# A change to a kernel

A Trainium2 kernel in raw Bass for eight cores. Each change is traced through the code before it is run; then its result is given, and at the end why.

## The inputs

The reference program's inputs, by name, type and shape, before any split over the cores:

~~~text
x: float32 [8, 128, 256]
ctx_2048: float32 [8, 128, 256]
mask_BxS2_bk0: bool [8, 128]
g_xattn: float32 [2]
g_ffn: float32 [2]
L0_ffn_gate_w: float32 [256, 8]
L0_ffn_gate_b: float32 [8]
L0_ffn_w1: float32 [8, 256, 1024]
L0_ffn_b1: float32 [8, 1024]
L0_ffn_w2: float32 [8, 1024, 256]
L0_ffn_b2: float32 [8, 256]
L1_ffn_gate_w: float32 [64, 256]
L1_ffn_experts_w1: float32 [64, 176, 256]
L1_ffn_experts_w2: float32 [64, 256, 176]
L1_ffn_shared_gate_up: float32 [704, 256]
L1_ffn_shared_down: float32 [256, 352]
~~~

## The kernel

This version passes the check below.

~~~python
import math
import concourse.bass as bass
from concourse import mybir
from contextlib import ExitStack
F32 = mybir.dt.float32
F32R = mybir.dt.float32r
U8 = mybir.dt.uint8
ALU = mybir.AluOpType
ACT = mybir.ActivationFunctionType
AX_X = mybir.AxisListType.X
CORES = 8
P = 128
B, S, D = 8, 128, 256
KD = D // P
E0, F0, TOP0 = 8, 1024, 2
E1, I1, TOP1, SH1 = 64, 176, 6, 352
EPS = 1e-5
NEG = -1e30
LEAST_MAX, LEAST_SUM = -1e29, 1e-30
UNIT = 512
CHUNKS = UNIT // P
PER_EXPERT0 = F0 // UNIT
FIRST1 = E0 * PER_EXPERT0
UNITS = FIRST1 + E1 * I1 // UNIT
UP, DOWN = KD * UNIT, CHUNKS * D
REP = P // E1
SH_CHUNKS = -(-SH1 // P)
SH_PAD = SH_CHUNKS * P
SH_UP, SH_DOWN = KD * 2 * SH_PAD, SH_CHUNKS * D
UP_SLOTS, DOWN_SLOTS, SPLIT_SLOTS, HID_SLOTS = 14, 10, 6, 3
X_T, CTX_T, X, MASK = 0, D, 2 * D, 3 * D
CTX, GATE0, GATE1 = MASK + S // 4, MASK + S // 4 + D, MASK + S // 4 + D + KD * E0
GATE_B = GATE1 + KD * E1
B1 = GATE_B + E0
GAINS = B1 + FIRST1 * CHUNKS
PACK = GAINS + 4
WARM_START, WARM_SCORE0, WARM_SOFTMAX0, WARM_NORM1, WARM_NORM2, WARM_NORM3 = 7, 2, 6, 10, 9, 6
ROUTE_STEP, TURN_STEP, B2_STEP = 1, 3, 4
LEAD = 2
def split_in(v):
    last = FIRST1 if v < FIRST1 else UNITS
    return range(1 if v == 0 else v + LEAD, min(v + LEAD + 1, last))
def place(v):
    return v if v < FIRST1 else v + 1
SHARED_PLACE = FIRST1
def ups_through(v):
    return v + 1 if v < FIRST1 else v + 3
def flamingo_kernel(nc, pack, b2, w_up, w_down, w_sh_up, w_sh_down, out):
    with ExitStack() as stack:
        def sb(name, shape, dt=F32):
            return stack.enter_context(nc.sbuf_tensor(name, shape, dt))
        def sem(name):
            return stack.enter_context(nc.semaphore(name))
        packed = sb("packed", [P, PACK])
        x_in_t = packed[:, X_T:CTX_T].rearrange("p (k s) -> p k s", k=KD)
        ctx_t = packed[:, CTX_T:X].rearrange("p (k m) -> p k m", k=KD)
        mask_sb = packed[:, MASK:CTX].bitcast(U8)
        ctx_tg = sb("ctx_tg", [P, KD, S])
        ctx_sb = packed[:, CTX:GATE0]
        gate_sb = [packed[:, GATE0:GATE1].rearrange("p (k e) -> p k e", k=KD),
                   packed[:, GATE1:GATE_B].rearrange("p (k e) -> p k e", k=KD)]
        gate_b = packed[:, GATE_B:B1]
        gains = packed[:, GAINS:PACK]
        b2_sb = sb("b2_sb", [E0, D])
        xs = packed[:, X:MASK]
        xn = sb("xn", [P, D])
        xc_t = sb("xc_t", [P, KD, S])
        xt = sb("xt", [P, KD, S])
        tanh_g = sb("tanh_g", [P, 4])
        ident = sb("ident", [P, P])
        mean_of = sb("mean_of", [P, P])
        minus_half = sb("minus_half", [P, 1])
        stats = sb("stats", [P, 9])
        mean_var = sb("mean_var", [P, 2])
        rstd = sb("rstd", [P, 1])
        masked = sb("masked", [P, S])
        zeros = sb("zeros", [P, P])
        probs = sb("probs", [P, S])
        probs_t = sb("probs_t", [P, S])
        score_scale = sb("score_scale", [P, 1])
        minus_scale = sb("minus_scale", [P, 1])
        row_max = sb("row_max", [P, 1])
        neg_max = sb("neg_max", [P, 1])
        row_sum = sb("row_sum", [P, 1])
        row_inv = sb("row_inv", [P, 1])
        row_gain = sb("row_gain", [P, 1])
        valid = sb("valid", [P, 1])
        score1 = sb("score1", [P, KD, D])
        logits = sb("logits", [P, E0])
        shifted = sb("shifted", [P, E0])
        base_e = sb("base_e", [P, E0])
        pext = [sb("pext0", [P, E0 + 8 - TOP0]), sb("pext1", [P, E1 + 8 - TOP1])]
        prep = [sb("prep0", [P, E0 + 8 - TOP0]), sb("prep1", [P, E1 + 8 - TOP1])]
        chosen = sb("chosen", [P, E1])
        top8 = sb("top8", [P, 8])
        comb0 = sb("comb0", [P, E0])
        comb0_t = sb("comb0_t", [E0, S])
        comb1 = sb("comb1", [P, E1, REP])
        comb1_t = sb("comb1_t", [P, S])
        up_sb = sb("up_sb", [P, UP_SLOTS, KD, UNIT])
        down_sb = sb("down_sb", [P, DOWN_SLOTS, DOWN])
        split = sb("split", [P, SPLIT_SLOTS, 2, DOWN], F32R)
        sh_up_sb = sb("sh_up_sb", [P, KD, 2 * SH_PAD])
        sh_down_sb = sb("sh_down_sb", [P, SH_DOWN])
        sh_split = sb("sh_split", [P, 2, SH_DOWN], F32R)
        act_sb = sb("act_sb", [P, 2, CHUNKS, S])
        hid = sb("hid", [P, 2, CHUNKS, S])
        hid_hi = sb("hid_hi", [P, HID_SLOTS, CHUNKS, S], F32R)
        hid_lo = sb("hid_lo", [P, HID_SLOTS, CHUNKS, S], F32R)
        def bank(name):
            return stack.enter_context(nc.psum_tensor(name, [P, 512], F32))
        ps_up = [bank(f"ps_up{i}") for i in range(3)]
        ps_o = [bank(f"ps_o{i}") for i in range(2)]
        ps_a, ps_b, ps_m = bank("ps_a"), bank("ps_b"), bank("ps_m")
        ps_turn = [ps_a, ps_b]
        first_in, second_in, third_in, b2_in, sh_up_in, sh_down_in, stored = (
            sem(n) for n in ("first_in", "second_in", "third_in", "b2_in", "sh_up_in", "sh_down_in", "stored"))
        up_in = [sem(f"up_in{s}") for s in range(UP_SLOTS)]
        down_in = [sem(f"down_in{s}") for s in range(DOWN_SLOTS)]
        const_ready, zeros_ready, vec, gains_ready = (sem(n) for n in ("const_ready", "zeros_ready", "vec", "gains_ready"))
        mean_done, xc_ready, var_ready, rstd_ready, xn_ready, xn_turned, xt_ready = (
            sem(n) for n in ("mean_done", "xc_ready", "var_ready", "rstd_ready", "xn_ready", "xn_turned", "xt_ready"))
        score0_done, max_ready, probs_ready, probs_turned, probs_t_ready, read0_done = (
            sem(n) for n in ("score0_done", "max_ready", "probs_ready", "probs_turned", "probs_t_ready", "read0_done"))
        score1_done, score1_ready, read1_done = (sem(n) for n in ("score1_done", "score1_ready", "read1_done"))
        logits_done, shifted_ready, expo_ready = (sem(n) for n in ("logits_done", "shifted_ready", "expo_ready"))
        comb_ready, comb_turned, comb0_t_ready, comb1_t_ready, b2_done = (
            sem(n) for n in ("comb_ready", "comb_turned", "comb0_t_ready", "comb1_t_ready", "b2_done"))
        w_hi, w_lo, sh_hi, sh_lo = (sem(n) for n in ("w_hi", "w_lo", "sh_hi", "sh_lo"))
        up_done, act_done, scaled, hid_hi_done, hid_lo_done, down_done, added = (
            sem(n) for n in ("up_done", "act_done", "scaled", "hid_hi_done", "hid_lo_done", "down_done", "added"))
        ctx_tg_ready, x_saved, x_final = sem("ctx_tg_ready"), sem("x_saved"), sem("x_final")
        block = stack.enter_context(nc.Block())
        @block.sync
        def _(sp):
            def load_unit(v):
                if v >= UP_SLOTS:
                    sp.wait_ge(up_done, ups_through(v - UP_SLOTS))
                sp.dma_start(up_sb[:, v % UP_SLOTS].rearrange("p k f -> p (k f)"), w_up[v]
                             ).then_inc(up_in[v % UP_SLOTS], 16)
                if v >= DOWN_SLOTS:
                    sp.wait_ge(w_lo, v - DOWN_SLOTS + 1)
                sp.dma_start(down_sb[:, v % DOWN_SLOTS], w_down[v]).then_inc(down_in[v % DOWN_SLOTS], 16)
            sp.dma_start(packed[:, 0:X], pack[:, 0:X]).then_inc(first_in, 16)
            sp.dma_start(packed[:, CTX:PACK], pack[:, CTX:PACK]).then_inc(third_in, 16)
            for v in range(FIRST1):
                load_unit(v)
            sp.dma_start(sh_up_sb[:].rearrange("p k f -> p (k f)"), w_sh_up).then_inc(sh_up_in, 16)
            sp.dma_start(sh_down_sb[:], w_sh_down).then_inc(sh_down_in, 16)
            for v in range(FIRST1, UNITS):
                load_unit(v)
            sp.wait_ge(x_final, 1)
            sp.dma_start(out, xs).then_inc(stored, 16)
            sp.wait_ge(stored, 16)
        @block.gpsimd
        def _(pool):
            def root(n):
                pool.wait_ge(var_ready, n + 1)
                pool.tensor_tensor(rstd[:], mean_var[:, 1:2], minus_half[:], ALU.pow).then_inc(rstd_ready, 1)
            pool.memset(ident[:], 0.0).then_inc(const_ready, 1)
            pool.wait_ge(const_ready, 1)
            pool.affine_select(out=ident[:], in_=ident[:], compare_op=ALU.not_equal, fill=1.0, base=0,
                               pattern=[[-1, P]], channel_multiplier=1).then_inc(const_ready, 1)
            pool.memset(mean_of[:], 1.0 / D).then_inc(const_ready, 1)
            pool.memset(minus_half[:], -0.5).then_inc(const_ready, 1)
            pool.memset(base_e[:], math.e).then_inc(const_ready, 1)
            pool.wait_ge(const_ready, 5)
            root(0)
            root(1)
            pool.wait_ge(shifted_ready, 1)
            pool.tensor_tensor(pext[0][:, 0:E0], base_e[:], shifted[:], ALU.pow).then_inc(expo_ready, 1)
            root(2)
            root(3)
        @block.tensor
        def _(pe):
            def keep_warm(times):
                for _ in range(times):
                    nc.tensor.matmul(ps_up[2][:, 0:P], zeros[:], zeros[:], start=True, stop=True)
            def turn_norm(n):
                pe.wait_ge(xn_ready, n)
                for k in range(KD):
                    nc.tensor.transpose(ps_turn[k][:, 0:S], xn[:, k * P:(k + 1) * P], ident[:]).then_inc(xn_turned, 1)
            def free_bank(task):
                if task - 3 == SHARED_PLACE + 1:
                    pe.wait_ge(scaled, 1)
                elif task >= 3:
                    pe.wait_ge(act_done, task - 2 if task - 3 <= SHARED_PLACE else task - 3)
                return ps_up[task % 3]
            def up(v):
                task = ups_through(v) - 1
                dst = free_bank(task)
                pe.wait_ge(up_in[v % UP_SLOTS], 16 * (v // UP_SLOTS + 1))
                for c in range(CHUNKS):
                    for k in range(KD):
                        m = nc.tensor.matmul(dst[:, c * S:(c + 1) * S], up_sb[:, v % UP_SLOTS, k, c * P:(c + 1) * P],
                                             xt[:, k, :], start=k == 0, stop=k == KD - 1)
                m.then_inc(up_done, 1)
            def up_shared_part(part):
                pe.wait_ge(sh_up_in, 16)
                dst = free_bank(SHARED_PLACE + part)
                for c in range(SH_CHUNKS):
                    for k in range(KD):
                        first = part * SH_PAD + c * P
                        m = nc.tensor.matmul(dst[:, c * S:(c + 1) * S], sh_up_sb[:, k, first:first + P],
                                             xt[:, k, :], start=k == 0, stop=k == KD - 1)
                m.then_inc(up_done, 1)
            def down_together(at, v, dst, start, stop):
                pe.wait_ge(w_lo, v + 1)
                pe.wait_ge(hid_lo_done, at + 1)
                weights = split[:, v % SPLIT_SLOTS]
                for c in range(CHUNKS):
                    hi, lo = hid_hi[:, at % HID_SLOTS, c, :], hid_lo[:, at % HID_SLOTS, c, :]
                    cols = slice(c * D, (c + 1) * D)
                    nc.tensor.matmul(dst, hi, weights[:, 0, cols], start=start and c == 0, stop=False)
                    nc.tensor.matmul(dst, hi, weights[:, 1, cols], start=False, stop=False)
                    m = nc.tensor.matmul(dst, lo, weights[:, 0, cols], start=False, stop=stop and c == CHUNKS - 1)
                m.then_inc(down_done, 1)
            def multiply_down(at, chunks, weights, dst, start, stop):
                pe.wait_ge(hid_lo_done, at + 1)
                for c in range(chunks):
                    hi, lo = hid_hi[:, at % HID_SLOTS, c, :], hid_lo[:, at % HID_SLOTS, c, :]
                    cols = slice(c * D, (c + 1) * D)
                    nc.tensor.matmul(dst[:].rearrange("p (h d) -> p h d", h=2), hi, weights[:, :, cols],
                                     start=start and c == 0, stop=False)
                    m = nc.tensor.matmul(dst[:, D:2 * D], lo, weights[:, 0, cols], start=False,
                                         stop=stop and c == chunks - 1)
                m.then_inc(down_done, 1)
            def down0(v):
                expert, part = divmod(v, PER_EXPERT0)
                if part == 0 and expert >= 2:
                    pe.wait_ge(added, expert - 1)
                down_together(v, v, ps_o[expert % 2][:, 0:D], part == 0, part == PER_EXPERT0 - 1)
            def down_shared():
                pe.wait_ge(sh_lo, 1)
                multiply_down(SHARED_PLACE, SH_CHUNKS, sh_split[:], ps_o[0], True, False)
            def down1(v):
                pe.wait_ge(w_lo, v + 1)
                multiply_down(place(v), CHUNKS, split[:, v % SPLIT_SLOTS], ps_o[0], False, v == UNITS - 2)
            def gate(layer):
                dst = (ps_m[:, 0:E0], ps_o[1][:, D:D + E1])[layer]
                for k in range(KD):
                    m = nc.tensor.matmul(dst, xt[:, k, :], gate_sb[layer][:, k, :], start=k == 0,
                                         stop=k == KD - 1)
                m.then_inc(logits_done, 1)
            pe.wait_ge(zeros_ready, 1)
            keep_warm(WARM_START)
            pe.wait_ge(const_ready, 3)
            pe.wait_ge(first_in, 16)
            for k in range(KD):
                m = nc.tensor.matmul(ps_a[:, 0:S], mean_of[:], x_in_t[:, k, :], start=k == 0, stop=k == KD - 1)
            m.then_inc(mean_done, 1)
            keep_warm(WARM_SCORE0)
            pe.wait_ge(xc_ready, 1)
            for k in range(KD):
                m = nc.tensor.matmul(ps_o[0][:, 0:S], xc_t[:, k, :], ctx_t[:, k, :], start=k == 0, stop=k == KD - 1)
            m.then_inc(score0_done, 1)
            keep_warm(WARM_SOFTMAX0)
            pe.wait_ge(probs_ready, 1)
            nc.tensor.transpose(ps_b[:, 0:S], probs[:], ident[:]).then_inc(probs_turned, 1)
            pe.wait_ge(third_in, 16)
            pe.wait_ge(probs_t_ready, 1)
            nc.tensor.matmul(ps_o[1][:, 0:D], probs_t[:], ctx_sb, start=True, stop=True).then_inc(read0_done, 1)
            keep_warm(WARM_NORM1)
            turn_norm(1)
            pe.wait_ge(xt_ready, KD)
            up(0)
            gate(0)
            up(1)
            for v in range(2, FIRST1):
                up(v)
                down0(v - 2)
                if v == TURN_STEP:
                    pe.wait_ge(comb_ready, 1)
                    nc.tensor.transpose(ps_m[0:E0, 0:S], comb0[:], ident[:]).then_inc(comb_turned, 1)
                if v == B2_STEP:
                    pe.wait_ge(b2_in, 16)
                    pe.wait_ge(comb0_t_ready, 1)
                    nc.tensor.matmul(ps_a[:, 0:D], comb0_t[:], b2_sb[:], start=True, stop=True).then_inc(b2_done, 1)
            down0(FIRST1 - 2)
            down0(FIRST1 - 1)
            keep_warm(WARM_NORM2)
            pe.wait_ge(xn_ready, 2)
            for k in range(KD):
                nc.tensor.matmul(ps_turn[k][:, 0:D], xn[:, k * P:(k + 1) * P], ctx_sb, start=True, stop=True
                                 ).then_inc(score1_done, 1)
            nc.tensor.matmul(ps_m[:, 0:D], ident[:], xs, start=True, stop=False)
            pe.wait_ge(ctx_tg_ready, 1)
            for k in range(KD):
                pe.wait_ge(score1_ready, k + 1)
                m = nc.tensor.matmul(ps_m[:, 0:D], ctx_tg[:, k, :], score1[:, k, :], start=False, stop=k == KD - 1)
            m.then_inc(read1_done, 1)
            keep_warm(WARM_NORM3)
            turn_norm(3)
            pe.wait_ge(xt_ready, 2 * KD)
            up_shared_part(0)
            gate(1)
            up_shared_part(1)
            up(FIRST1)
            pe.wait_ge(comb_ready, 2)
            nc.tensor.transpose(ps_a[:, 0:S], comb1[:].rearrange("p e r -> p (e r)"), ident[:]
                                ).then_inc(comb_turned, 1)
            up(FIRST1 + 1)
            down_shared()
            for v in range(FIRST1 + 2, UNITS):
                up(v)
                down1(v - 2)
            down1(UNITS - 2)
            down_together(place(UNITS - 1), UNITS - 1, ps_o[1][:, 0:D], True, True)
        @block.scalar
        def _(act):
            def upper_weights(v):
                act.wait_ge(down_in[v % DOWN_SLOTS], 16 * (v // DOWN_SLOTS + 1))
                if v >= SPLIT_SLOTS:
                    act.wait_ge(down_done, place(v - SPLIT_SLOTS) + 1)
                nc.scalar.activation(split[:, v % SPLIT_SLOTS, 0, :], down_sb[:, v % DOWN_SLOTS, :], ACT.Copy
                                     ).then_inc(w_hi, 1)
            def upper_shared():
                act.wait_ge(sh_down_in, 16)
                nc.scalar.activation(sh_split[:, 0, :], sh_down_sb[:], ACT.Copy).then_inc(sh_hi, 1)
            def upper_hidden(at, chunks):
                act.wait_ge(scaled, at - SHARED_PLACE + 1)
                act.wait_ge(down_done, at - HID_SLOTS + 1)
                nc.scalar.activation(hid_hi[:, at % HID_SLOTS, 0:chunks, :], hid[:, at % 2, 0:chunks, :], ACT.Copy
                                     ).then_inc(hid_hi_done, 1)
            def gelu(v):
                act.wait_ge(up_done, ups_through(v))
                if v >= 2:
                    act.wait_ge(hid_lo_done, v - 1)
                for c in range(CHUNKS):
                    col = B1 + v * CHUNKS + c
                    m = nc.scalar.activation(hid[:, v % 2, c, :], ps_up[v % 3][:, c * S:(c + 1) * S],
                                             ACT.Gelu_apprx_tanh, bias=packed[:, col:col + 1])
                m.then_inc(act_done, 1)
            def silu(at, task, chunks):
                act.wait_ge(up_done, task + 1)
                if at >= SHARED_PLACE + 2:
                    act.wait_ge(scaled, at - SHARED_PLACE - 1)
                nc.scalar.activation(act_sb[:, at % 2, 0:chunks, :].rearrange("p c s -> p (c s)"),
                                     ps_up[task % 3][:, 0:chunks * S], ACT.Silu).then_inc(act_done, 1)
            def turned_half(n):
                act.wait_ge(xn_turned, KD * n + 1)
                nc.scalar.activation(xt[:, 0, :], ps_turn[0][:, 0:S], ACT.Copy).then_inc(xt_ready, 1)
            act.dma_start(packed[:, X:CTX], pack[:, X:CTX]).then_inc(second_in, 16)
            act.dma_start(b2_sb[:], b2).then_inc(b2_in, 16)
            nc.scalar.preload_act_table(ACT.Exp)
            act.wait_ge(third_in, 16)
            nc.scalar.activation(tanh_g[:], gains, ACT.Tanh).then_inc(gains_ready, 1)
            act.wait_ge(max_ready, 1)
            nc.scalar.activation(probs[:], masked[:], ACT.Exp, bias=neg_max[:], scale=score_scale[:],
                                 accum_out=row_sum[:]).then_inc(probs_ready, 1)
            act.wait_ge(probs_turned, 1)
            nc.scalar.activation(probs_t[:], ps_b[:, 0:S], ACT.Copy).then_inc(probs_t_ready, 1)
            nc.scalar.preload_act_table(ACT.Gelu_apprx_tanh)
            upper_weights(0)
            turned_half(0)
            for v in range(FIRST1):
                gelu(v)
                for u in split_in(v):
                    upper_weights(u)
                if v == TURN_STEP:
                    act.wait_ge(comb_turned, 1)
                    nc.scalar.activation(comb0_t[:], ps_m[0:E0, 0:S], ACT.Copy).then_inc(comb0_t_ready, 1)
            nc.scalar.preload_act_table(ACT.Sigmoid)
            upper_shared()
            for u in range(FIRST1, FIRST1 + LEAD):
                upper_weights(u)
            for k in range(KD):
                act.wait_ge(score1_done, k + 1)
                nc.scalar.activation(score1[:, k, :], ps_turn[k][:, 0:D], ACT.Sigmoid, scale=float(S) ** -0.5
                                     ).then_inc(score1_ready, 1)
            nc.scalar.preload_act_table(ACT.Exp)
            turned_half(1)
            act.wait_ge(xn_ready, 3)
            nc.scalar.activation(xs, ps_m[:, 0:D], ACT.Copy).then_inc(x_saved, 1)
            act.wait_ge(shifted_ready, 2)
            nc.scalar.activation(pext[1][:, 0:E1], ps_o[1][:, D:D + E1], ACT.Exp, bias=neg_max[:]).then_inc(expo_ready, 1)
            nc.scalar.preload_act_table(ACT.Silu)
            silu(SHARED_PLACE, SHARED_PLACE, SH_CHUNKS)
            upper_hidden(SHARED_PLACE, SH_CHUNKS)
            for v in range(FIRST1, UNITS):
                silu(place(v), ups_through(v) - 1, CHUNKS)
                for u in split_in(v):
                    upper_weights(u)
                upper_hidden(place(v), CHUNKS)
        @block.vector
        def _(dve):
            count = [0]
            def link(ins):
                count[0] += 1
                ins.then_inc(vec, 1)
                dve.wait_ge(vec, count[0])
            def count_in(ins):
                count[0] += 1
                ins.then_inc(vec, 1)
            def statistics(x):
                link(nc.vector.bn_stats(stats[:, 0:6], x))
                nc.vector.bn_aggr(mean_var[:], stats[:]).then_inc(var_ready, 1)
            def normalize(n, x):
                statistics(x)
                dve.wait_ge(rstd_ready, n + 1)
                nc.vector.tensor_scalar(xn[:], x, mean_var[:, 0:1], rstd[:], ALU.subtract, ALU.mult
                                        ).then_inc(xn_ready, 1)
            def turned_half(n):
                dve.wait_ge(xn_turned, KD * n + KD)
                nc.vector.tensor_copy(xt[:, 1, :], ps_turn[1][:, 0:S]).then_inc(xt_ready, 1)
            def lower_weights(v):
                dve.wait_ge(w_hi, v + 1)
                slot = v % SPLIT_SLOTS
                nc.vector.tensor_tensor(split[:, slot, 1, :], down_sb[:, v % DOWN_SLOTS, :],
                                        split[:, slot, 0, :].bitcast(F32), ALU.subtract).then_inc(w_lo, 1)
            def lower_shared():
                dve.wait_ge(sh_hi, 1)
                nc.vector.tensor_tensor(sh_split[:, 1, :], sh_down_sb[:], sh_split[:, 0, :].bitcast(F32),
                                        ALU.subtract).then_inc(sh_lo, 1)
            def lower_hidden(at, chunks):
                slot = at % HID_SLOTS
                nc.vector.tensor_tensor(hid_lo[:, slot, 0:chunks, :], hid[:, at % 2, 0:chunks, :],
                                        hid_hi[:, slot, 0:chunks, :].bitcast(F32), ALU.subtract
                                        ).then_inc(hid_lo_done, 1)
            def split_hidden0(v):
                dve.wait_ge(act_done, v + 1)
                if v >= HID_SLOTS:
                    dve.wait_ge(down_done, v - HID_SLOTS + 1)
                link(nc.vector.tensor_copy(hid_hi[:, v % HID_SLOTS], hid[:, v % 2]))
                lower_hidden(v, CHUNKS)
            def shift0():
                dve.wait_ge(logits_done, 1)
                link(nc.vector.tensor_tensor(logits[:], ps_m[:, 0:E0], gate_b, ALU.add))
                link(nc.vector.tensor_reduce(row_max[:], logits[:], AX_X, ALU.max))
                nc.vector.tensor_scalar(shifted[:], logits[:], row_max[:], None, ALU.subtract
                                        ).then_inc(shifted_ready, 1)
            def shift1():
                dve.wait_ge(logits_done, 2)
                link(nc.vector.tensor_reduce(row_max[:], ps_o[1][:, D:D + E1], AX_X, ALU.max))
                nc.vector.tensor_scalar(neg_max[:], row_max[:], -1.0, None, ALU.mult).then_inc(shifted_ready, 1)
            def choose(layer):
                n, top = ((E0, TOP0), (E1, TOP1))[layer]
                dve.wait_ge(expo_ready, layer + 1)
                link(nc.vector.max(top8[:], pext[layer][:]))
                count_in(nc.vector.tensor_reduce(row_sum[:], top8[:, 0:top], AX_X, ALU.add))
                link(nc.vector.memset(top8[:, top:8], -1.0))
                count_in(nc.vector.match_replace(prep[layer][:], top8[:], pext[layer][:], 0.0))
                link(nc.vector.reciprocal(row_inv[:], row_sum[:]))
                if layer == 0:
                    count_in(nc.vector.tensor_tensor(row_inv[:], row_inv[:], tanh_g[:, 2:3], ALU.mult))
                link(nc.vector.tensor_tensor(chosen[:, 0:n], pext[layer][:, 0:n], prep[layer][:, 0:n], ALU.subtract))
            def route0():
                choose(0)
                nc.vector.tensor_scalar(comb0[:], chosen[:, 0:E0], row_inv[:], None, ALU.mult
                                        ).then_inc(comb_ready, 1)
            def route1():
                choose(1)
                nc.vector.tensor_scalar(comb1[:], chosen[:].unsqueeze(2).broadcast_to([P, E1, REP]), row_inv[:], None,
                                        ALU.mult).then_inc(comb_ready, 1)
            def add_expert(e):
                dve.wait_ge(down_done, PER_EXPERT0 * (e + 1))
                nc.vector.scalar_tensor_tensor(xs, ps_o[e % 2][:, 0:D], comb0[:, e:e + 1], xs, ALU.mult, ALU.add
                                               ).then_inc(added, 1)
                dve.wait_ge(added, e + 1)
            def scale(v):
                at = place(v)
                dve.wait_ge(act_done, at + 1)
                if at >= SHARED_PLACE + 2:
                    dve.wait_ge(hid_hi_done, at - SHARED_PLACE - 1)
                dve.wait_ge(hid_lo_done, at - 1)
                nc.vector.tensor_tensor(hid[:, at % 2], act_sb[:, at % 2],
                                        comb1_t[:].unsqueeze(1).broadcast_to([P, CHUNKS, S]), ALU.mult
                                        ).then_inc(scaled, 1)
            def lower_hidden1(at, chunks):
                dve.wait_ge(hid_hi_done, at - SHARED_PLACE + 1)
                lower_hidden(at, chunks)
            nc.vector.memset(zeros[:], 0.0).then_inc(zeros_ready, 1)
            nc.vector.memset(masked[:], NEG)
            nc.vector.memset(pext[0][:], -1.0)
            nc.vector.memset(stats[:, 6:8], 0.0)
            nc.vector.memset(stats[:, 8:9], D * EPS)
            link(nc.vector.memset(pext[1][:], -1.0))
            dve.wait_ge(first_in, 16)
            dve.wait_ge(mean_done, 1)
            nc.vector.tensor_tensor(xc_t[:], x_in_t, ps_a[:, 0:S].unsqueeze(1).broadcast_to([P, KD, S]), ALU.subtract
                                    ).then_inc(xc_ready, 1)
            dve.wait_ge(second_in, 16)
            statistics(xs)
            dve.wait_ge(score0_done, 1)
            link(nc.vector.copy_predicated(masked[:], mask_sb, ps_o[0][:, 0:S]))
            count_in(nc.vector.tensor_reduce(row_max[:], masked[:], AX_X, ALU.max))
            dve.wait_ge(rstd_ready, 1)
            count_in(nc.vector.tensor_scalar(score_scale[:], rstd[:], float(D) ** -0.5, None, ALU.mult))
            link(nc.vector.tensor_scalar(minus_scale[:], rstd[:], -float(D) ** -0.5, None, ALU.mult))
            nc.vector.tensor_scalar(neg_max[:], row_max[:], LEAST_MAX, minus_scale[:], ALU.max, ALU.mult
                                    ).then_inc(max_ready, 1)
            count_in(nc.vector.tensor_scalar(valid[:], row_max[:], NEG, None, ALU.is_gt))
            dve.wait_ge(probs_ready, 1)
            dve.wait_ge(gains_ready, 1)
            link(nc.vector.tensor_scalar(row_sum[:], row_sum[:], LEAST_SUM, None, ALU.max))
            link(nc.vector.reciprocal(row_inv[:], row_sum[:]))
            link(nc.vector.scalar_tensor_tensor(row_gain[:], row_inv[:], tanh_g[:, 0:1], valid[:], ALU.mult, ALU.mult))
            dve.wait_ge(read0_done, 1)
            link(nc.vector.scalar_tensor_tensor(xs, ps_o[1][:, 0:D], row_gain[:], xs, ALU.mult, ALU.add))
            normalize(1, xs)
            turned_half(0)
            lower_weights(0)
            shift0()
            for v in range(FIRST1):
                split_hidden0(v)
                for u in split_in(v):
                    lower_weights(u)
                if v == ROUTE_STEP:
                    route0()
                if v == B2_STEP:
                    dve.wait_ge(b2_done, 1)
                    link(nc.vector.tensor_tensor(xs, ps_a[:, 0:D], xs, ALU.add))
                    nc.vector.tensor_scalar(ctx_tg[:], ctx_t, tanh_g[:, 1:2], None, ALU.mult
                                            ).then_inc(ctx_tg_ready, 1)
                if v >= 2 * PER_EXPERT0 and v % PER_EXPERT0 == 0:
                    add_expert(v // PER_EXPERT0 - 2)
            add_expert(E0 - 2)
            add_expert(E0 - 1)
            normalize(2, xs)
            lower_shared()
            lower_weights(FIRST1)
            dve.wait_ge(read1_done, 1)
            normalize(3, ps_m[:, 0:D])
            turned_half(1)
            shift1()
            route1()
            dve.wait_ge(act_done, SHARED_PLACE + 1)
            dve.wait_ge(up_done, SHARED_PLACE + 2)
            nc.vector.tensor_tensor(hid[:, SHARED_PLACE % 2, 0:SH_CHUNKS, :].rearrange("p c s -> p (c s)"),
                                    ps_up[(SHARED_PLACE + 1) % 3][:, 0:SH_PAD],
                                    act_sb[:, SHARED_PLACE % 2, 0:SH_CHUNKS, :].rearrange("p c s -> p (c s)"), ALU.mult
                                    ).then_inc(scaled, 1)
            dve.wait_ge(comb_turned, 2)
            link(nc.vector.tensor_copy(comb1_t[:], ps_a[:, 0:S]))
            lower_hidden1(SHARED_PLACE, SH_CHUNKS)
            for v in range(FIRST1, UNITS):
                scale(v)
                if v + LEAD - 1 < UNITS:
                    lower_weights(v + LEAD - 1)
                lower_hidden1(place(v), CHUNKS)
            dve.wait_ge(down_done, place(UNITS - 2) + 1)
            dve.wait_ge(x_saved, 1)
            for half in range(2):
                link(nc.vector.scalar_tensor_tensor(xs, ps_o[0][:, half * D:(half + 1) * D], tanh_g[:, 3:4], xs,
                                                    ALU.mult, ALU.add))
            dve.wait_ge(down_done, place(UNITS - 1) + 1)
            nc.vector.scalar_tensor_tensor(xs, ps_o[1][:, 0:D], tanh_g[:, 3:4], xs, ALU.mult, ALU.add
                                           ).then_inc(x_final, 1)
def kernel(**inputs):
    import numpy as np
    import concourse.bacc as bacc
    from concourse.bass_utils import run_bass_kernel_spmd
    a = {k: np.ascontiguousarray(v) for k, v in inputs.items()}
    def up_units(cols, width):
        return cols.reshape(KD, P, -1, width).transpose(2, 1, 0, 3).reshape(-1, P, KD * width)
    def down_units(rows, n):
        return rows.reshape(-1, n, P, D).transpose(0, 2, 1, 3).reshape(-1, P, n * D)
    def by_chunk(rows):
        return rows.reshape(E1, I1 // REP, REP, D).transpose(1, 0, 2, 3).reshape(E1 * I1, D)
    w1_0 = a["L0_ffn_w1"].transpose(1, 0, 2).reshape(D, E0 * F0)
    w1_1 = by_chunk(a["L1_ffn_experts_w1"]).T
    w2_1 = by_chunk(a["L1_ffn_experts_w2"].transpose(0, 2, 1))
    w_up = np.concatenate([up_units(w1_0, UNIT), up_units(w1_1, UNIT)])
    w_down = np.concatenate([down_units(a["L0_ffn_w2"].reshape(E0 * F0, D), CHUNKS), down_units(w2_1, CHUNKS)])
    gap = np.zeros((SH_PAD - SH1, D), np.float32)
    gate_up = a["L1_ffn_shared_gate_up"]
    w_sh_up = up_units(np.concatenate([gate_up[:SH1], gap, gate_up[SH1:], gap]).T, 2 * SH_PAD)[0]
    w_sh_down = down_units(np.concatenate([a["L1_ffn_shared_down"].T, gap]), SH_CHUNKS)[0]
    def by_feature(cols):
        return cols.reshape(KD, P, -1).transpose(1, 0, 2).reshape(P, -1)
    def on_all(row):
        return np.repeat(row[None], P, axis=0)
    gains = np.concatenate([a["g_xattn"], a["g_ffn"]])
    shared = {"b2": a["L0_ffn_b2"], "w_up": w_up, "w_down": w_down, "w_sh_up": w_sh_up, "w_sh_down": w_sh_down}
    maps = []
    for core in range(CORES):
        x, ctx = a["x"][core], a["ctx_2048"][core]
        mask = on_all(a["mask_BxS2_bk0"][core].astype(np.uint8)).view(np.float32)
        own = {
            "pack": np.concatenate([by_feature(x.T), by_feature(ctx.T), x, mask, ctx, by_feature(a["L0_ffn_gate_w"]),
                                    by_feature(a["L1_ffn_gate_w"].T), on_all(a["L0_ffn_gate_b"]),
                                    a["L0_ffn_b1"].reshape(-1, P).T, on_all(gains)], axis=1),
        }
        maps.append({f"in_{k}": np.ascontiguousarray(v) for k, v in {**own, **shared}.items()})
    nc = bacc.Bacc("TRN2", target_bir_lowering=False, num_devices=1)
    args = {n: nc.dram_tensor(n, v.shape, mybir.dt.from_np(v.dtype), kind="ExternalInput").ap()
            for n, v in maps[0].items()}
    out = nc.dram_tensor("out_x", (S, D), F32, kind="ExternalOutput").ap()
    flamingo_kernel(nc, args["in_pack"], args["in_b2"], args["in_w_up"], args["in_w_down"], args["in_w_sh_up"],
                    args["in_w_sh_down"], out)
    r = run_bass_kernel_spmd(nc, maps, core_ids=list(range(CORES)))
    return np.stack([r.results[c]["out_x"] for c in range(CORES)])
~~~

## The check

Each version is built for the chip and then run in the instruction-level simulator with its race detector on. The run must end, and the outputs must be finite and agree with the reference within bounds. A version can fail by a data race, a semaphore race, a deadlock, NaN or inf, wrong values, a read of memory that it has not written, or a refusal by the build. The simulator fills memory that was never written with NaN and refuses most reads of bytes that still belong to an earlier tile.

## Change 1, to the kernel above

~~~diff
--- before.py
+++ after.py
@@ -35,6 +35,7 @@
 GAINS = B1 + FIRST1 * CHUNKS
 PACK = GAINS + 4
 WARM_START, WARM_SCORE0, WARM_SOFTMAX0, WARM_NORM1, WARM_NORM2, WARM_NORM3 = 7, 2, 6, 10, 9, 6
+BREAK = 5
 ROUTE_STEP, TURN_STEP, B2_STEP = 1, 3, 4
 LEAD = 2
 def split_in(v):
@@ -265,7 +266,9 @@
             pe.wait_ge(xt_ready, KD)
             up(0)
             gate(0)
+            keep_warm(BREAK)
             up(1)
+            keep_warm(BREAK)
             for v in range(2, FIRST1):
                 up(v)
                 down0(v - 2)
@@ -295,7 +298,9 @@
             up_shared_part(0)
             gate(1)
             up_shared_part(1)
+            keep_warm(BREAK)
             up(FIRST1)
+            keep_warm(BREAK)
             pe.wait_ge(comb_ready, 2)
             nc.tensor.transpose(ps_a[:, 0:S], comb1[:].rearrange("p e r -> p (e r)"), ident[:]
                                 ).then_inc(comb_turned, 1)
~~~

### Trace

1. Hunks in order.
   - Hunk 1 adds `BREAK = 5`, a plain count.
   - Hunk 2 adds `keep_warm(BREAK)` after `gate(0)` and again after `up(1)`. Each call is five matmuls into `ps_up[2][:, 0:P]`, reading `zeros`, with no semaphore.
   - Hunk 3 adds the same call after `up_shared_part(1)` and after `up(FIRST1)`.

2. Operands. `keep_warm` issues `nc.tensor.matmul(ps_up[2][:, 0:P], zeros[:], zeros[:], start=True, stop=True)`. The output is 128 fp32 columns, 512 bytes, inside one 2 KiB bank. `zeros` is [128, 128] F32, written by `nc.vector.memset(zeros[:], 0.0).then_inc(zeros_ready, 1)`, and PE has already passed `pe.wait_ge(zeros_ready, 1)`. No later line writes `zeros`. The operands are legal and written, and no space is added.

3. Which task owns which bank? `up(v)` uses `task = ups_through(v) - 1` and `ps_up[task % 3]`. Task 0 takes bank 0, task 1 bank 1, task 2 bank 2. `FIRST1 = 8 * 2 = 16`, so the last layer 0 unit, v=15, is task 15 in bank 0. Shared part 0 is task 16, bank 16 % 3 = 1. Shared part 1 is task 17, bank 17 % 3 = 2. `up(16)` has `ups_through(16) = 19`, so it is task 18, bank 0. `up(17)` is task 19, bank 1.

4. First added call, after `gate(0)`. Does anything live sit in bank 2? `up(0)` filled bank 0 and `gate(0)` wrote `ps_m[:, 0:E0]`. Bank 2 has held only earlier `keep_warm` output. `gelu(0)` reads `ps_up[0]`, and DVE's `shift0` reads `ps_m`. No reader of bank 2 exists yet, so this call is harmless.

5. Second added call, after `up(1)`. Unit 1 is in bank 1, and `gelu(1)` reads `ps_up[1]`. The next writer of bank 2 is `up(2)`, whose first matmul has `start=k == 0`. MATMULs start and complete in program order, so the zeros land before it and are overwritten. `gelu(2)` waits `up_done` 3, incremented only by that later group. The `start=True` flag clears bits in bank 2 only, and no accumulation group is open there. Closed by queue order and `up_done`.

6. Third added call, after `up_shared_part(1)`. That part has just put the shared gate-up product in bank 2, columns 0 to 383 (`SH_CHUNKS` = 3, `SH_PAD` = 384). Its last matmul raises `up_done` to 18. Who reads it? DVE: `dve.wait_ge(act_done, SHARED_PLACE + 1)` (17), `dve.wait_ge(up_done, SHARED_PLACE + 2)` (18), then the `tensor_tensor` with input `ps_up[(SHARED_PLACE + 1) % 3][:, 0:SH_PAD]`, which is `ps_up[2]`.

7. Does PE wait for that read before the warm matmuls? In `up_shared_part(1)`, `free_bank(17)` takes the `elif` branch: task - 3 = 14, so it waits `act_done` 15. That protects the old content of bank 2, not the new one. `keep_warm` itself has no wait. The wait that releases this content is `if task - 3 == SHARED_PLACE + 1: pe.wait_ge(scaled, 1)`, which applies to task 20, that is `up(18)`, well after the added calls. The DVE read needs only `up_done` 18, which precedes the zeros. So the zero writes and the DVE read of columns 0 to 127 are unordered.

8. Could DVE be ordered ahead by some other chain? The read comes after `route1()`, which needs `expo_ready` 2 from ACT, and after `silu` of the shared part. PE needs none of these to issue five matmuls directly behind the shared group. On the likely schedule the zeros land first and chunk 0 of the shared hidden product becomes zero, giving wrong values as well. If the timings meet, it is also a same-bank access by two engines, which the Trainium skill's PSUM page says raises a collision and is not arbitrated.

9. Fourth added call, after `up(16)`. `free_bank(18)` waits `act_done` 16 because task - 3 = 15. This concerns bank 0 and says nothing of DVE's read of bank 2. `pe.wait_ge(comb_ready, 2)` stands after the call, and even that increment comes from `route1`, ahead of the DVE read. The same unordered pair arises again.

10. Other effects. No semaphore count changes, since `keep_warm` increments nothing, so no deadlock or semaphore race arises. `zeros` times `zeros` is finite, so no NaN arises.

11. Weighing. The layer 0 calls are clean. The layer 1 calls overwrite `ps_up[2]` while shared part 1 is still unread, and no wait orders the two engines. Zeroed shared features are a likely consequence in the values, but the race detector should meet the unordered PE write and DVE read during the run, before any output is compared. The forecast is a data race on `ps_up[2]`.

Verdict before the run: it fails with a data race (chance of passing: 2 in 100).

### Result

The version failed with a data race.

~~~text
PsumBankConflict: PSUM bank conflict (core 0): DVE READ(ps_up2) and the earlier PE WRITE(ps_up2) both use PSUM bank 2, partitions 0-31, and nothing orders them: the earlier instruction is PE instruction #418 and engine DVE is only synchronized with PE instructions through #403.
Prior Instruction I-718 :  PE Matmult out=[dt.float32@ps_up2_set:[[512, 128], [1, 128]]] in=[dt.float32@zeros_set:[[128, 128], [1, 128]], dt.float32@zeros_set:[[128, 128], [1, 128]]] start_tensor_calc=True stop_tensor_calc=True tile_size=(128, 128) tile_position=(0, 0) 
Current Instruction I-1770 : DVE TensorTensor wait:S[up_done]>=18 out=[dt.float32@hid_set:[[1024, 128], [1, 384]]] in=[dt.float32@ps_up2_set:[[512, 128], [1, 384]], dt.float32@act_sb_set:[[1024, 128], [1, 384]]] op=AluOpType.mult  update:S[scaled]++1
~~~

## Trying a fix

Steps 6, 7 and 9 found it: PE #418, a `zeros` matmul, writes `ps_up2` with nothing ordering DVE's read, whose wait is `up_done` 18. Both layer 1 calls need a released bank; `ps_b` was last read before `xt_ready` 4 and is not used again.

~~~diff
--- before.py
+++ after.py
@@ -175,7 +175,7 @@
         @block.tensor
         def _(pe):
-            def keep_warm(times):
+            def keep_warm(times, dst=ps_up[2]):
                 for _ in range(times):
-                    nc.tensor.matmul(ps_up[2][:, 0:P], zeros[:], zeros[:], start=True, stop=True)
+                    nc.tensor.matmul(dst[:, 0:P], zeros[:], zeros[:], start=True, stop=True)
             def turn_norm(n):
                 pe.wait_ge(xn_ready, n)
@@ -299,7 +299,7 @@
             gate(1)
             up_shared_part(1)
-            keep_warm(BREAK)
+            keep_warm(BREAK, ps_b)
             up(FIRST1)
-            keep_warm(BREAK)
+            keep_warm(BREAK, ps_b)
             pe.wait_ge(comb_ready, 2)
             nc.tensor.transpose(ps_a[:, 0:S], comb1[:].rearrange("p e r -> p (e r)"), ident[:]
~~~

DVE's `turned_half(1)` is the last reader of `ps_b`, and its increment belongs to the four in `xt_ready` that PE awaits before `up_shared_part(0)`. The layer 1 zeros therefore follow every reader, and `ps_up[2]` keeps its product. The layer 0 calls stay in a bank without live data. No count or allocation changes. The remaining risk is an overlooked later use of `ps_b`; the printed code shows none, so a pass is expected. Chance of passing: 96 in 100.

The patched version passed the check.

The run confirms that nothing unordered is left in the simulated version, which was not run on a chip. The patch cures the fault: the layer 1 zeros go to a bank without live data, no wait is added, and all four calls keep their five matmuls, so nothing is given up. `ps_o[0]` would serve too, released by `xn_ready` 2 and started afresh in `down_shared`. The two redirected calls were not tested apart.

## Why change 1 failed

The deciding rule is on the Trainium skill's PSUM page: accesses by two engines to one bank and quadrant need a semaphore between them.

Before the change, no PE line wrote this bank between the shared group and task 20, whose `free_bank` waits for `scaled`.

On a chip. If the zeros land first, chunk 0 of the shared up product is lost silently. If the accesses overlap, the page gives a collision error and wrong reads.

The trace in hindsight. Steps 6, 7 and 9 decided it and hold: they put shared part 1 in bank 2, found that the waits of tasks 17 and 18 do not cover its unread content, and placed the `scaled` wait at task 20. Step 9 carries the pair that the message likely names; step 7 gave the third call more weight, but the trace called both unordered. The result confirms that no hidden chain orders the two accesses. Step 8's order, zeros first, agrees with the message, which names the PE write as the earlier access in the simulator; the order on a chip is not measured. The patched version bears out that the layer 0 calls may stay in bank 2, as steps 4 and 5 found.

To carry over. When filler matmuls are added to a PE stream, check that the bank they write holds no result still unread at that point. A wait that frees the bank for a later task does not protect its contents from writes issued before that wait.
